# A change to a kernel

A Trainium2 kernel in raw Bass. Each change is traced through the code before it is run; then its result is given, and at the end why.

## The inputs

From the reference program:

~~~python
kernel_name = 'mk_prb_d1_jaxref_r8_8176f8'
_drawn_inputs = setup_inputs
def setup_inputs(seed: int=0):
    np.random.seed(seed)
    _w = jnp.asarray
    def _L0_attn_setup():
        import jax, jax.numpy as jnp
        import numpy as np
        B, S, D, H, DH = (4, 256, 128, 16, 64)
        SCALE = 1.0 / DH ** 0.5
        LN_EPS = 1e-05
        def _layer_norm(x, gamma, beta):
            mu = jnp.mean(x, axis=-1, keepdims=True)
            var = jnp.mean(jnp.square(x - mu), axis=-1, keepdims=True)
            return gamma * (x - mu) * jax.lax.rsqrt(var + LN_EPS) + beta
        key = jax.random.key(seed)
        ks = jax.random.split(key, 5)
        h = jax.random.normal(ks[0], (B, S, D), dtype=jnp.float32)
        Wq = SCALE * jax.random.normal(ks[1], (D, H * DH), dtype=jnp.float32)
        Wk = SCALE * jax.random.normal(ks[2], (D, H * DH), dtype=jnp.float32)
        Wv = SCALE * jax.random.normal(ks[3], (D, H * DH), dtype=jnp.float32)
        Wo = SCALE * jax.random.normal(ks[4], (H * DH, D), dtype=jnp.float32)
        gamma = jnp.ones((D,), dtype=jnp.float32)
        beta = jnp.zeros((D,), dtype=jnp.float32)
        return {'h': h, 'Wq': Wq, 'Wk': Wk, 'Wv': Wv, 'Wo': Wo, 'gamma': gamma, 'beta': beta}
    _L0_attn_in = _L0_attn_setup()
    def _L0_ffn_setup():
        import jax, jax.numpy as jnp
        import numpy as np
        D_MODEL, D_FF, N_EXPERTS, TOP_K = (128, 256, 8, 2)
        B, S = (2, 256)
        key = jax.random.key(seed)
        ks = jax.random.split(key, 6)
        sd = 1.0 / np.sqrt(D_MODEL)
        sf = 1.0 / np.sqrt(D_FF)
        return {'x': jax.random.normal(ks[0], (B, S, D_MODEL), jnp.float32), 'router_w': jax.random.normal(ks[1], (N_EXPERTS, D_MODEL), jnp.float32) * sd, 'gate_w': jax.random.normal(ks[2], (N_EXPERTS, D_MODEL, D_FF), jnp.float32) * sd, 'gate_b': jnp.zeros((N_EXPERTS, D_FF), jnp.float32), 'up_w': jax.random.normal(ks[3], (N_EXPERTS, D_MODEL, D_FF), jnp.float32) * sd, 'up_b': jnp.zeros((N_EXPERTS, D_FF), jnp.float32), 'down_w': jax.random.normal(ks[4], (N_EXPERTS, D_FF, D_MODEL), jnp.float32) * sf, 'down_b': jnp.zeros((N_EXPERTS, D_MODEL), jnp.float32)}
    _L0_ffn_in = _L0_ffn_setup()
    _d = {'L0_attn_h': _L0_attn_in['h'], 'L0_attn_Wq': _L0_attn_in['Wq'], 'L0_attn_Wk': _L0_attn_in['Wk'], 'L0_attn_Wv': _L0_attn_in['Wv'], 'L0_attn_Wo': _L0_attn_in['Wo'], 'L0_attn_gamma': _L0_attn_in['gamma'], 'L0_attn_beta': _L0_attn_in['beta'], 'L0_ffn_router_w': _L0_ffn_in['router_w'], 'L0_ffn_gate_w': _L0_ffn_in['gate_w'], 'L0_ffn_gate_b': _L0_ffn_in['gate_b'], 'L0_ffn_up_w': _L0_ffn_in['up_w'], 'L0_ffn_up_b': _L0_ffn_in['up_b'], 'L0_ffn_down_w': _L0_ffn_in['down_w'], 'L0_ffn_down_b': _L0_ffn_in['down_b']}
    _x0 = _d['L0_attn_h']
    _d['L0_attn_h'] = jax.random.normal(jax.random.fold_in(jax.random.key(seed), 1), (4, 512, 128), dtype=_x0.dtype)
    del _x0
    return _d
def setup_inputs(seed=0):
    import zlib
    import numpy as np
    out = dict(_drawn_inputs(seed))
    spreads = {'L0_attn_gamma': (1.0, 0.2),
     'L0_attn_beta': (0.0, 0.1),
     'L0_ffn_gate_b': (0.0, 0.339),
     'L0_ffn_up_b': (0.0, 0.336),
     'L0_ffn_down_b': (0.0, 0.1)}
    factors = {}
    for name, (base, spread) in spreads.items():
        noise = np.random.default_rng([zlib.crc32(name.encode()), seed]).standard_normal(out[name].shape)
        drawn = base * np.exp(spread * noise) if base else spread * noise
        out[name] = jnp.asarray(drawn.astype(out[name].dtype))
    for name, factor in factors.items():
        out[name] = (out[name] * factor).astype(out[name].dtype)
    return out
~~~

## The kernel

This version passes the check below. Parts that the changes do not touch are left out, as marked.

~~~python
from contextlib import ExitStack
import concourse.bass as bass
from concourse import mybir
ALU = mybir.AluOpType
ACT = mybir.ActivationFunctionType
AX = mybir.AxisListType
F32 = mybir.dt.float32
F32R = mybir.dt.float32r
I32 = mybir.dt.int32
U32 = mybir.dt.uint32
P = 128
B, S, D = 4, 512, 128
T = B * S
NT = T // P
TB = S // P
DH = 64
NP = 8
E = 8
F = 256
NF = F // P
TILES = 39
GROUPS = 10
# ... lines 23 to 35 stand in the diff
        def sem(name):
            return ctx.enter_context(nc.semaphore(name))
        ident = sb("ident", [P, P])
        ones = sb("ones", [P, P])
        ones_r = sb("ones_r", [P, P], F32R)
        pick = sb("pick", [P, TB])
        rest = sb("rest", [P, NT, D])
        xn = sb("xn", [P, NT, ROW])
        acc = sb("acc", [P, 3 * TB, D])
        gb = sb("gb", [P, 2, D])
        prob = sb("prob", [P, NT, E])
# ... lines 47 to 65 left out
        own = sb("own", [P, 2, E])
        sel = sb("sel", [P, 2, 4 * GROUPS])
        sel_r = sb("sel_r", [P, 4 * GROUPS], F32R)
        table = sb("table", [1, 4 * GROUPS], I32)
        pos = sb("pos", [P, 2, NT], U32)
        slot_cols = sb("slot_cols", [P, 2, NT, 2])
        wcol = sb("wcol", [P, 4 * GROUPS])
        home = sb("home", [P, 4 * GROUPS], U32)
# ... lines 74 to 81 stand in the diff
        v_now = sb("v_now", [P, TB, NP * P])
        k_hi = sb("k_hi", [P, 2, S], F32R)
        k_lo = sb("k_lo", [P, 2, S], F32R)
        q_hi = sb("q_hi", [P, 2, S], F32R)
        q_lo = sb("q_lo", [P, 2, S], F32R)
        shift = sb("shift", [P, 2, S], F32R)
        q_top = sb("q_top", [P, 2, P])
        psums = sb("psums", [P, 3, 2, S])
# ... lines 90 to 101 left out
        wqk_hi = nc.alloc_sbuf_tensor_at("wqk_hi", [P, 2, NP * P], F32R, offset=top - 4 * 16384)
        wqk_lo = nc.alloc_sbuf_tensor_at("wqk_lo", [P, 2, NP * P], F32R, offset=top - 4 * 16384 + 8192)
        xt_hi = nc.alloc_sbuf_tensor_at("xt_hi", [P, T], F32R, offset=top - 16384)
        xt_lo = nc.alloc_sbuf_tensor_at("xt_lo", [P, T], F32R, offset=top - 8192)
# ... lines 106 to 108 left out
        y_in = nc.alloc_sbuf_tensor_at("y_in", [P, 2, NT, D], F32, offset=top - 2 * 16384)
# ... lines 110 to 119 left out
        wqk = raw[:, 0:2 * NP * P].rearrange("p (a n) -> p a n", a=2)
        wv_in = raw[:, 2 * NP * P:3 * NP * P]
        zeros = psums[:, 2, :, :].rearrange("p h s -> p (h s)")[:, 0:4 * ROW].rearrange("p (k f) -> p k f", k=4)
        psum = ctx.enter_context(nc.psum_tensor("psum", [P, 8, 512], F32))
        sc_bank = 0
        k_bank, q_bank, v_bank, share_bank, o_bank, den_bank = 0, 1, 2, 3, 6, 7
        turned = psum[:, 4, 0:P]
        turn_bank = 5
# ... lines 128 to 136 stand in the diff
        wv_rounded = sem("wv_rounded")
        wv_split = sem("wv_split")
        wqk_rounded = sem("wqk_rounded")
        w_split = sem("w_split")
        w_split_all = sem("w_split_all")
        stat_step = sem("stat_step")
        var_ready = sem("var_ready")
        var_log = sem("var_log")
        root_ready = sem("root_ready")
        root_step = sem("root_step")
        scale_ready = sem("scale_ready")
        xn_ready = sem("xn_ready")
        xt_turned = sem("xt_turned")
        xt_hi_ready = sem("xt_hi_ready")
        xt_lo_ready = sem("xt_lo_ready")
# ... lines 152 to 157 stand in the diff
        route_step = sem("route_step")
        shifted = sem("shifted")
        marked = sem("marked")
        picked = sem("picked")
        exp_ready = sem("exp_ready")
        den_kept = sem("den_kept")
        weight_ready = sem("weight_ready")
        slots_ready = sem("slots_ready")
        counted = sem("counted")
        counts_kept = sem("counts_kept")
        table_ready = sem("table_ready")
        table_summed = sem("table_summed")
        table_kept = sem("table_kept")
        placed = sem("placed")
        weight_put = sem("weight_put")
# ... lines 173 to 178 stand in the diff
        bias_rounded = sem("bias_rounded")
        bias_split = sem("bias_split")
        qk_ready = sem("qk_ready")
        hi_ready = sem("hi_ready")
        lo_ready = sem("lo_ready")
        top_scores = sem("top_scores")
        top_ready = sem("top_ready")
        top_turned = sem("top_turned")
# ... lines 187 to 217 left out
        beta_added = sem("beta_added")
# ... lines 219 to 223 left out
        out_ready = sem("out_ready")
        stored = sem("stored")
        UNITS = NP * B
        LAST = UNITS - 1
        FIRST = [(t, 0) for t in range(TB)]
        def slices(u):
# ... lines 230 to 233 left out
            b, j = (u - 1) // NP, (u - 1) % NP
            if j < TB:
                return [(TB * b + j, 1, v_bank)] if b else []
            return [(TB * (b + 1) + j - TB, 0, v_bank)] if b + 1 < B else []
        def slices_before(u):
            return len(FIRST) + sum(len(slices(i)) for i in range(u))
        def bank_of_share(u):
            return share_bank if u + 4 < UNITS else k_bank
# ... lines 242 to 245 left out
        def att(b):
            tiles = slice(TB * b, TB * b + TB)
            return acc[:, tiles, :] if b < B - 1 else xn[:, tiles, 0:D]
        def att_tile(t):
            return acc[:, t, :] if t < (B - 1) * TB else xn[:, t, 0:D]
        def scatter_plan():
            order = [(b, slot, t) for b, slot in ((3, 0), (2, 0), (3, 1), (0, 0), (2, 1), (1, 0), (0, 1), (1, 1))
# ... lines 253 to 257 left out
        def _(pe):
            def turn(b, bank):
                for k in range(TB):
                    pe.wait_ge(xn_ready, TB * b + k + 1)
                    mm = pe.transpose(psum[:, bank, P * k:P * k + P], xn[:, TB * b + k, 0:D], ident[:, :])
                mm.then_inc(xt_turned, 1)
            def turn_rows():
                pe.wait_ge(rows_loaded, 48)
                pe.transpose(psum[:, share_bank, 64:64 + E], rows[:, :], ident[0:E, 0:E])
                for a in range(2):
                    mm = pe.matmul(psum[:, share_bank, 128 + D * a:128 + D * a + D], ones[0:1, :], grow[:, a, :],
                                   start=True, stop=True)
                mm.then_inc(rows_turned, 1)
            def project_v(t, half, bank):
                cols, tok = slice(512 * half, 512 * half + 512), slice(P * t, P * t + P)
                o = psum[:, bank, :]
                pe.matmul(o, xt_hi[:, tok], wv_hi[:, cols], start=True, stop=False)
                pe.matmul(o, xt_hi[:, tok], wv_lo[:, cols], start=False, stop=False)
                pe.matmul(o, xt_lo[:, tok], wv_hi[:, cols], start=False, stop=True).then_inc(v_ready, 1)
# ... lines 277 to 287 stand in the diff
                tok, cols = slice(S * b, S * b + S), slice(P * pair, P * pair + P)
                if pair == 0:
                    pe.wait_ge(*((xt_lo_ready, b + 1) if u else (xt_hi_ready, 1)))
                if u == 0:
                    pe.wait_ge(w_split, 2)
                if u == 2:
                    pe.wait_ge(w_split_all, 1)
                for which, bank in ((1, k_bank), (0, q_bank)):
                    o = psum[:, bank + 2 if u == 1 else bank, :]
                    pe.matmul(o, wqk_hi[:, which, cols], xt_hi[:, tok], start=True, stop=False)
                    pe.matmul(o, wqk_lo[:, which, cols], xt_hi[:, tok], start=False, stop=False)
                    if u == 0 and which:
                        pe.wait_ge(xt_lo_ready, 1)
                    pe.matmul(o, wqk_hi[:, which, cols], xt_lo[:, tok], start=False, stop=True).then_inc(qk_ready, 1)
            def scores_for_max(u, qt):
# ... lines 303 to 307 left out
                for h in range(2):
                    of = slice(DH * h, DH * h + DH)
                    mm = pe.matmul(psum[:, mx_bank(qt) + h, :], q_hi[of, par, P * qt:P * qt + P], k_hi[of, par, :],
                                   start=True, stop=True)
                mm.then_inc(top_scores, 1)
# ... lines 313 to 315 left out
            def scores(u, kt):
                par, keys = u % 2, slice(P * kt, P * kt + P)
                for n, (of_k, of_q) in enumerate(((k_hi, q_hi), (k_lo, q_hi), (k_hi, q_lo))):
                    for h in range(2):
                        of = slice(DH * h, DH * h + DH)
                        pe.matmul(psum[:, sc_bank + 2 * (kt % 2) + h, :], of_k[of, par, keys], of_q[of, par, :],
                                  start=(n == 0), stop=False)
            def scores_shift(u, kt):
                for h in range(2):
                    of = slice(DH * h, DH * h + DH)
                    mm = pe.matmul(psum[:, sc_bank + 2 * (kt % 2) + h, :], ones_r[of, :], shift[of, u % 2, :],
                                   start=False, stop=True)
                mm.then_inc(scores_ready, 1)
            def values(u, kt):
                pair, par = u % NP, u % 2
                o = psum[:, last_o_bank if last(u) else o_bank, :]
                for h in range(2):
                    at = P * pair + DH * h
                    mm = pe.matmul(o[DH * h:DH * h + DH, :], v_now[:, kt, at:at + DH],
                                   probs[:, par, kt, h, :], start=(kt == 0), stop=(kt == TB - 1))
                if kt == TB - 1:
                    mm.then_inc(pv_done, 1)
            def denominators(u):
                pe.wait_ge(sums_ready, u + 1)
                o = psum[:, last_den_bank if last(u) else den_bank, :]
                for h in range(2):
                    mm = pe.matmul(o[DH * h:DH * h + DH, :], ones[:, 0:DH], psums[:, u % 2, h, :],
                                   start=True, stop=True)
                mm.then_inc(den_ready, 1)
            def output_share(u, bank):
                pe.wait_ge(o_ready, u + 1)
                for t in range(TB):
                    mm = pe.matmul(psum[:, bank, P * t:P * t + P], o_norm[:, P * t:P * t + P],
                                   wo_sb[:, u % NP, :], start=True, stop=True)
                mm.then_inc(wo_ready, 1)
            def last_shares():
                pe.wait_ge(o_ready, LAST)
                pe.wait_ge(added, LAST - 1)
                for t in range(TB):
                    pe.matmul(psum[:, t, 0:D], o_norm[:, P * t:P * t + P], wo_sb[:, (LAST - 1) % NP, :],
                              start=True, stop=False)
                for t in range(TB):
                    if t % 2 == 0:
                        pe.wait_ge(o_ready, LAST + 1 + t // 2)
                    pe.matmul(psum[:, t, 0:D], o_raw[:, 1, P * t:P * t + P], wo_sb[:, LAST % NP, :],
                              start=False, stop=True).then_inc(wo_ready, 1)
            def unit(u):
                more = u + 1 < UNITS
                for kt in range(TB):
# ... lines 365 to 370 left out
                    if kt == 1:
# ... lines 372 to 375 left out
                        if u == 1:
                            pe.wait_ge(rows_kept, 3)
# ... lines 378 to 387 left out
                    if more:
                        if kt == 0:
                            if 3 <= u <= 5:
                                pe.wait_ge(xt_lo_ready, u - 1)
                            if u == 2 or 6 <= u <= 8:
                                pe.wait_ge(logits_kept, u - 4 if u > 2 else 1)
# ... lines 394 to 410 left out
                for n, (t, half, bank) in enumerate(slices(u)):
# ... lines 412 to 414 left out
                    project_v(t, half, bank)
# ... lines 416 to 424 left out
                if u == 1:
                    pe.wait_ge(rows_kept, 3)
                    route_logits(0, turn_bank)
                if 2 <= u <= 4:
                    turn(u - 1, turn_bank)
                if 5 <= u <= 7:
                    route_logits(u - 4, turn_bank)
# ... lines 432 to 441 left out
            def count_slots():
                pe.wait_ge(slots_ready, 1)
                chosen = routed[:, 3, :, :].rearrange("p t e -> p (t e)")
                pe.matmul(psum[:, turn_bank, 0:P], upper_ones[:, :], chosen, start=True, stop=True)
                pe.matmul(psum[:, turn_bank, P:2 * P], ones[:, :], chosen, start=True, stop=True).then_inc(counted, 1)
            def sum_table():
                pe.wait_ge(table_ready, 1)
                pe.matmul(psum[0:1, turn_bank, 0:4 * GROUPS], whose_r[:, :], sel_r[:, :], start=True, stop=True)\
                  .then_inc(table_summed, 1)
            def turn_group(g):
# ... lines 452 to 454 left out
                for k in range(4):
                    mm = pe.transpose(psum[:, in_bank, P * k:P * k + P], xs_in[:, g % 2, k, 0:D], ident[:, :])
                mm.then_inc(xs_turned, 1)
            def gate_up(i, e):
                g, o = i // 4, psum[:, gate_bank + i % 2, :]
                tok = slice(P * (i % 4), P * (i % 4) + P)
# ... lines 461 to 467 left out
                pe.matmul(o, xst_hi[:, g % 2, tok], of_hi, start=True, stop=False)
                pe.matmul(o, xst_hi[:, g % 2, tok], of_lo, start=False, stop=False)
                pe.matmul(o, xst_lo[:, g % 2, tok], of_hi, start=False, stop=False)
# ... lines 471 to 478 left out
            def turn_hidden(i):
# ... lines 480 to 482 left out
                for c in range(NF):
                    mm = pe.transpose(psum[:, hid_bank, P * c:P * c + P], hid[:, P * c:P * c + P], ident[:, :])
                mm.then_inc(hid_turned, 1)
            def down(i, e):
                pe.wait_ge(hid_kept, i + 1)
                for c in range(NF):
                    mm = pe.matmul(psum[:, y_bank + i % 4, 0:D], hid_t[:, i % 2, P * c:P * c + P],
                                   wd[c][:, bass.ds(e, 1), :].rearrange("p n d -> p (n d)"),
                                   start=False, stop=(c == NF - 1))
                mm.then_inc(down_ready, 1)
# ... lines 493 to 514 left out
            keep_warm(WARM)
            turn(0, turn_bank)
            keep_warm(FILL)
# ... lines 518 to 541 left out
        def _(act):
            def inverse_root(b):
                g = slice(TB * b, TB * b + TB)
# ... lines 545 to 548 left out
            def norm(b):
                act.wait_ge(scale_ready, b)
                for t in range(TB * b, TB * b + TB):
                    act.activation(xn[:, t, 0:D], rest[:, t, :], ACT.Identity, bias=small[:, 3, t:t + 1],
                                   scale=small[:, 2, t:t + 1]).then_inc(xn_ready, 1)
            def base_inverse_root(b):
                g = slice(TB * b, TB * b + TB)
                act.wait_ge(base_var, b + 1)
                act.activation(small[:, 5, g], small[:, 4, g], ACT.Ln).then_inc(base_log, 1)
                act.wait_ge(base_log, b + 1)
                act.activation(small[:, 6, g], small[:, 5, g], ACT.Exp, scale=-0.5).then_inc(base_root, 1)
            def round_w(e):
                act.wait_ge(w_loaded[e % 2], 32 * (e // 2) + 32)
# ... lines 562 to 571 stand in the diff
                act.wait_ge(xt_turned, b + 1)
                act.activation(xt_hi[:, S * b:S * b + S], psum[:, bank, :], ACT.Copy).then_inc(xt_hi_ready, 1)
            def keep_v(n, t, half, bank):
# ... lines 575 to 584 stand in the diff
                act.activation(k_hi[:, par, :], psum[:, k_bank + first, :], ACT.Copy).then_inc(hi_ready, 1)
                act.wait_ge(qk_ready, 2 * u + 2)
                act.activation(q_hi[:, par, :], psum[:, q_bank + first, :], ACT.Copy).then_inc(hi_ready, 1)
            def copy_output(u):
                act.wait_ge(pv_done, u + 1)
                act.activation(o_raw[:, u % 2, :], psum[:, o_bank, :], ACT.Copy).then_inc(o_copied, 1)
            def guess_inverse(u):
                act.wait_ge(den_ready, u + 1)
                if last(u):
# ... lines 594 to 597 left out
            def exponent(u, kt):
                act.wait_ge(scores_ready, 4 * u + kt + 1)
                bank = sc_bank + 2 * (kt % 2)
                act.activation(probs[:, u % 2, kt, :, :], psum[:, bank:bank + 2, :], ACT.Exp, scale=SCALE)\
                   .then_inc(probs_ready, 1)
            def unit(u):
# ... lines 604 to 609 left out
                for kt in range(TB):
                    exponent(u, kt)
                if u + 2 < UNITS:
                    upper(u + 2)
                for n, (t, half, bank) in enumerate(slices(u)):
                    if n:
                        keep_rows()
                    keep_v(slices_before(u) + n, t, half, bank)
# ... lines 618 to 623 stand in the diff
                    act.wait_ge(bias_split, 1)
                if u >= 1:
                    guess_inverse(u - 1)
                if u == HOST - 1:
                    round_group(0)
# ... lines 629 to 638 stand in the diff
                    inverse_root(u)
# ... lines 640 to 647 stand in the diff
                       .then_inc(counts_kept, 1)
                    act.activation(scan[:, 0, 8:, :].rearrange("p t e -> p (t e)"), psum[:, turn_bank, P:2 * P], ACT.Copy)\
                       .then_inc(counts_kept, 1)
                if u == 18:
                    act.wait_ge(table_summed, 1)
                    act.activation(table[:, :], psum[0:1, turn_bank, 0:4 * GROUPS], ACT.Copy).then_inc(table_kept, 1)
            def silu(i):
                act.wait_ge(gate_ready, i + 1)
# ... lines 656 to 658 left out
            def keep_hidden(i):
# ... lines 660 to 662 left out
                act.activation(hid_t[:, i % 2, :], psum[:, hid_bank, 0:2 * P], ACT.Copy).then_inc(hid_kept, 1)
            def round_group(g):
                act.wait_ge(xs_turned, g + 1)
                if g >= 2:
                    act.wait_ge(gate_ready, 4 * g - 4)
                act.activation(xst_hi[:, g % 2, :], psum[:, in_bank, :], ACT.Copy).then_inc(xst_hi_ready, 1)
            def experts():
                for i in range(TILES + 1):
                    if i < TILES:
                        silu(i)
                    if i % 4 == 1 and i // 4 + 1 < GROUPS:
                        round_group(i // 4 + 1)
# ... lines 675 to 689 stand in the diff
                unit(u)
            copy_output(LAST - 1)
            guess_inverse(LAST)
            base_inverse_root(B - 1)
        @block.vector
        def _(dve):
            step = 0
            def variances(b):
                nonlocal step
                dve.wait_ge(x_loaded[b], 16)
                for t in range(TB * b, TB * b + TB):
                    dve.bn_stats(stats[:, t, :], rest[:, t, :]).then_inc(stat_step, 1)
# ... lines 702 to 707 left out
                g = slice(TB * b, TB * b + TB)
                dve.tensor_scalar(small[:, 0, g], mv[:, g, 1], EPS, None, ALU.add).then_inc(var_ready, 1)
            def roots(b):
                nonlocal step
                dve.wait_ge(root_ready, b + 1)
                g = slice(TB * b, TB * b + TB)
# ... lines 714 to 722 left out
            def norm(b):
                for t in range(TB * b, TB * b + TB):
                    dve.scalar_tensor_tensor(out=xn[:, t, 0:D], in0=rest[:, t, :], scalar=mv[:, t, 0:1],
                                             in1=small[:, 2, t:t + 1].to_broadcast([P, D]),
                                             op0=ALU.subtract, op1=ALU.mult).then_inc(xn_ready, 1)
            def lower_xt(b, bank):
                dve.wait_ge(xt_hi_ready, b + 1)
                dve.tensor_tensor(xt_lo[:, S * b:S * b + S], psum[:, bank, :],
# ... lines 731 to 738 stand in the diff
                dve.wait_ge(hi_ready, 2 * u + 2 - which)
                dve.tensor_tensor(lo[:, par, :], psum[:, bank, :], hi[:, par, :].bitcast(F32), ALU.subtract)\
                   .then_inc(lo_ready, 1)
            def maximum(u, qt):
                dve.wait_ge(top_scores, 4 * u + qt + 1)
                tops = q_top[:, u % 2, :].rearrange("p (h t) -> p h t", h=2)
                dve.tensor_reduce(tops[:, :, qt], psum[:, mx_bank(qt):mx_bank(qt) + 2, :], AX.X, ALU.max)\
                   .then_inc(top_ready, 1)
# ... lines 747 to 757 left out
            def invert_more(u):
                dve.wait_ge(inv_ready, 2 * u + 1)
                dve.scalar_tensor_tensor(out=inv_den[:, :], in0=inv_den[:, :], scalar=2.0, in1=guess[:, :],
                                         op0=ALU.subtract, op1=ALU.mult).then_inc(inv_ready, 1)
            def unit(u):
                more = u + 1 < UNITS
                if u == HOST:
                    experts()
                if more:
# ... lines 767 to 773 stand in the diff
                    lower(u + 2, 0)
                if more:
                    set_shift(u + 1)
                if u == 0:
                    keep_router_rest()
                if u >= 2:
                    add_share(u - 2, bank_of_share(u - 2))
                if u >= 1:
                    invert(u - 1)
# ... lines 783 to 788 stand in the diff
                    keep_weights(0)
                    lower_group(0)
                if u in (10, 18, 26):
                    base_variances((u - 10) // 8)
                if u == 8:
                    dve.wait_ge(logits_kept, B)
                    dve.tensor_reduce(per_token[:, 0, :], prob[:, :, :], AX.X, ALU.max).then_inc(marked, 1)
                if 9 <= u <= 11:
# ... lines 797 to 802 left out
            def add_share(u, bank):
                b = u // NP
# ... lines 805 to 807 left out
                if u == NP * (B - 1):
                    for slot in range(2):
                        dve.wait_ge(scattered[b][slot], 16 * TB)
                so_far = att(b) if u % NP else xn[:, TB * b:TB * b + TB, 0:D]
                dve.tensor_tensor(att(b), so_far, psum[:, bank, :].rearrange("p (t d) -> p t d", t=TB),
                                  ALU.subtract).then_inc(added, 1)
            done = 0
            def base_variances(b):
                nonlocal done
                g = slice(TB * b, TB * b + TB)
                dve.wait_ge(added, NP * b + NP)
# ... lines 819 to 826 left out
            def base_roots(first, last):
                nonlocal done
                g = slice(TB * first, TB * last + TB)
# ... lines 830 to 839 left out
            def centre(t):
                dve.scalar_tensor_tensor(out=att_tile(t), in0=att_tile(t), scalar=mv[:, t, 0:1], in1=gb[:, 0, :],
                                         op0=ALU.subtract, op1=ALU.mult).then_inc(scaled, 1)
            def finish(t):
                dve.wait_ge(scaled, t + 1)
                dve.scalar_tensor_tensor(out=rest[:, t, :], in0=att_tile(t), scalar=small[:, 6, t:t + 1],
                                         in1=rest[:, t, :], op0=ALU.mult, op1=ALU.add).then_inc(out_ready, 1)
            def sum_y(b):
                dve.wait_ge(y_loaded[b], 32)
                dve.wait_ge(beta_added, B)
                part = rest[:, TB * b:TB * b + TB, :]
                for slot in range(2):
                    if slot:
                        dve.wait_ge(y_summed, 2 * (B - 1 - b) + 1)
                    elif b < B - 1:
                        dve.wait_ge(out_ready, TB * b + TB)
                    dve.tensor_tensor(part, part, y_in[:, slot, TB * b:TB * b + TB, :], ALU.add).then_inc(y_summed, 1)
            def last_norm():
# ... lines 858 to 860 left out
                for half in range(2):
                    cols = slice(256 * half, 256 * half + 256)
                    dve.tensor_tensor(o_raw[:, 1, cols], psum[:, last_o_bank, cols], inv_den[:, cols], ALU.mult)\
                       .then_inc(o_ready, 1)
            def last_rows():
                first, done_at = (B - 1) * TB, done
                g = slice(first, NT)
                def add(t):
                    dve.wait_ge(wo_ready, LAST + t)
                    dve.tensor_tensor(att_tile(first + t), att_tile(first + t), psum[:, t, 0:D], ALU.subtract)\
# ... lines 871 to 890 left out
                dve.wait_ge(base_root, B)
                half, root, product = (small[:, n, g] for n in (4, 6, 7))
                dve.scalar_tensor_tensor(out=product, in0=half, scalar=-0.5, in1=root, op0=ALU.mult, op1=ALU.mult)\
# ... lines 894 to 903 left out
            def lower_group(g):
                dve.wait_ge(xst_hi_ready, g + 1)
                dve.tensor_tensor(xst_lo[:, g % 2, :], psum[:, in_bank, :], xst_hi[:, g % 2, :].bitcast(F32),
                                  ALU.subtract).then_inc(xst_lo_ready, 1)
# ... lines 908 to 925 left out
            def experts():
                base_roots(0, 2)
                for i in range(TILES + 2):
# ... lines 929 to 933 left out
                    if i >= 2:
                        keep_y(i - 2)
                    if 5 <= i < 17:
                        centre(i - 5)
                    if i == 17:
                        dve.wait_ge(beta_added, B)
                    if 17 <= i < 29:
                        finish(i - 17)
# ... lines 942 to 952 stand in the diff
            dve.wait_ge(pick_made, 2)
            for t in range(TB):
                maximum(0, t)
            lower(1, 1)
            set_shift(0)
            lower(1, 0)
            for u in range(UNITS):
                unit(u)
# ... lines 961 to 965 left out
        def _(pool):
# ... lines 967 to 989 left out
            def norm_scales(b):
                g = slice(TB * b, TB * b + TB)
# ... lines 992 to 1004 left out
            def split(e):
                pool.wait_ge(w_rounded, e + 1)
                pool.tensor_tensor(w_lo[:, e, :], stage[:, e % 2, :], w_hi[:, e, :].bitcast(F32), ALU.subtract)\
# ... lines 1008 to 1021 left out
            logit, power, slot0, slot1 = prob[:, :, :], routed[:, 2, :, :], routed[:, 0, :, :], routed[:, 1, :, :]
# ... lines 1023 to 1025 left out
            def mark_first():
                pool.wait_ge(marked, 1)
                pool.tensor_tensor(routed[:, 0, :, :], logit, spread(best), ALU.subtract).then_inc(shifted, 1)
# ... lines 1029 to 1031 left out
            def first_slot():
                pool.wait_ge(marked, 2)
                pool.wait_ge(exp_ready, 1)
                ordered(pool.tensor_tensor(slot0, chosen, spread(mark), ALU.subtract))
# ... lines 1036 to 1038 left out
            def mark_second():
                pool.wait_ge(marked, 3)
                ordered(pool.tensor_tensor(chosen, chosen, spread(second), ALU.subtract))
                ordered(pool.tensor_scalar(chosen, chosen, 0.0, None, ALU.is_equal))
                pool.tensor_tensor(chosen, chosen, first_of, ALU.mult).then_inc(picked, 1)
            def second_slot():
                pool.wait_ge(marked, 4)
                ordered(pool.tensor_tensor(slot1, chosen, spread(mark), ALU.subtract))
# ... lines 1047 to 1051 left out
            def count_up():
# ... lines 1053 to 1058 left out
                ordered(pool.tensor_tensor(filled[:, :, :], scan[:, 0, NT + 7, :].unsqueeze(2).to_broadcast([P, E, NT]),
                                           steps128[:, :].unsqueeze(1).to_broadcast([P, E, NT]), ALU.subtract))
# ... lines 1061 to 1082 left out
            def tell_tiles():
# ... lines 1084 to 1089 left out
                pool.tensor_tensor(sel_r[:, :], sel[:, 0, :], sel[:, 1, :], ALU.subtract).then_inc(table_ready, 1)
            def set_weights(b):
                g = slice(TB * b, TB * b + TB)
                pool.wait_ge(scattered[b][0], 16 * TB)
                pool.tensor_scalar(xn[:, g, D:], slot_cols[:, 1, g, :], 0.0, None, ALU.add).then_inc(weight_put, 1)
            def scatter(b, slot, t):
                if slot == 0 and t == 3 * TB:
                    pool.wait_ge(placed, 1)
                    pool.wait_ge(zeroed, 16 * GROUPS)
                if slot == 1 and t % TB == 0:
                    set_weights(b)
                    pool.wait_ge(weight_put, (3, 4, 2, 1)[b])
                pool.indirect_dma_start(out=xs[:, :], out_offset=bass.IndirectOffsetOnAxis(ap=pos[:, slot, t:t + 1], axis=0),
                                        in_=xn[:, t, :], in_offset=None).then_inc(scattered[b][slot], 16)
# ... lines 1104 to 1110 left out
            def extra(u):
# ... lines 1112 to 1128 left out
                if 17 <= u <= HOST - 2:
                    for b, slot, t in scatter_plan()[u - 17]:
                        scatter(b, slot, t)
            def add_beta():
                pool.wait_ge(xn_ready, NT)
                for b in range(B):
                    part = rest[:, TB * b:TB * b + TB, :]
                    pool.tensor_tensor(part, part, gb[:, 1, :].unsqueeze(1).to_broadcast([P, TB, D]), ALU.add)\
                        .then_inc(beta_added, 1)
# ... lines 1138 to 1145 left out
            pool.wait_ge(zeros_made, 1)
            pool.memset(zeros[:, :, D + 1], float(4 * T)).then_inc(zeros_made, 1)
            pool.wait_ge(const_made, 5)
            pool.tensor_tensor(pick[:, :], ident[:, 0:TB], ident[:, DH:DH + TB], ALU.add).then_inc(pick_made, 1)
            pool.wait_ge(pick_made, 1)
            pool.tensor_scalar(pick[:, :], pick[:, :], -1.0, None, ALU.mult).then_inc(pick_made, 1)
            def split_wv(half):
                cols = slice(512 * half, 512 * half + 512)
# ... lines 1154 to 1162 stand in the diff
            pool.tensor_tensor(wqk_lo[:, :, 2 * P:], wqk[:, :, 2 * P:], wqk_hi[:, :, 2 * P:].bitcast(F32), ALU.subtract)\
                .then_inc(w_split_all, 1)
            pool.memset(upper_ones[:, :], 1.0).then_inc(const_made, 1)
            pool.memset(bias_r[:, :].bitcast(F32), 0.0).then_inc(const_made, 1)
            pool.memset(is_lo[:, :], -1.0).then_inc(const_made, 1)
            pool.wait_ge(const_made, 8)
            pool.affine_select(out=upper_ones[:, :], in_=upper_ones[:, :], compare_op=ALU.is_gt, fill=0.0,
                               base=0, pattern=[[1, P]], channel_multiplier=-1).then_inc(const_made, 1)
# ... lines 1171 to 1178 left out
            for slot in range(2):
                pool.iota(slot_cols[:, slot, :, 1], [[P, NT]], base=T * slot, channel_multiplier=1,
# ... lines 1181 to 1197 left out
            for u in range(UNITS):
# ... lines 1199 to 1203 left out
                        send_y(i)
                if 2 <= u <= 4:
                    norm_scales(u - 1)
                first_sums(u)
                if u == 0:
                    pool.wait_ge(zeroed, 16 * GROUPS)
                other_sums(u)
                if u == 0:
# ... lines 1212 to 1217 stand in the diff
                sp.dma_start(stage[:, e % 2, 0:F], gate_w[e, :, :]).then_inc(w_loaded[e % 2], 16)
                sp.dma_start(stage[:, e % 2, F:2 * F], up_w[e, :, :]).then_inc(w_loaded[e % 2], 16)
            def load_group(g):
                if g >= 2:
                    sp.wait_ge(xs_turned, g - 1)
                    sp.wait_ge(wcol_kept, g - 1)
                sp.dma_start(xs_in[:, g % 2, :, :], xs[4 * P * g:4 * P * g + 4 * P, :].rearrange("(k p) f -> p k f", p=P))\
                  .then_inc(xs_loaded[g % 2], 16)
            def load_y(b):
# ... lines 1227 to 1241 stand in the diff
                sp.dma_start(bias_in[row:row + E, F:2 * F], up_b).then_inc(bias_loaded, 16)
                sp.dma_start(bias_in[row:row + E, 2 * F:], down_b).then_inc(bias_loaded, 16)
            load_expert(0)
            load_expert(1)
            sp.wait_ge(zeros_made, 2)
            for g in range(GROUPS):
                sp.dma_start(xs[4 * P * g:4 * P * g + 4 * P, :].rearrange("(k p) f -> p k f", p=P), zeros)\
                  .then_inc(zeroed, 16)
            for e in range(2, E):
                sp.wait_ge(w_parted, e - 1)
                load_expert(e)
            sp.wait_ge(qk_ready, 4 * NP)
            for c in range(NF):
                sp.dma_start(wd[c][:, :, :], down_w[:, P * c:P * c + P, :].rearrange("e p d -> p e d")).then_inc(wd_loaded, 16)
            sp.wait_ge(qk_ready, 2 * UNITS)
            for b in range(B):
                for slot in range(2):
                    sp.wait_ge(scattered[b][slot], 16 * TB)
            for g in range(GROUPS):
                load_group(g)
            for n in range(4):
                sp.wait_ge(y_sent[n], 16 * len(range(n, TILES, 4)))
            sp.wait_ge(gate_ready, TILES)
            for b in (3, 2, 1, 0):
                load_y(b)
# ... lines 1267 to 1277 stand in the diff
        'L0_ffn_down_b']
_OUTS = [((4, 512, 128), 'float32')]
def kernel(**inputs):
    import numpy as _np
    import concourse.bacc as _bacc
    from concourse import mybir as _mybir
    from concourse.bass_utils import run_bass_kernel_spmd as _run
    nc = _bacc.Bacc("TRN2", target_bir_lowering=False, num_devices=1)
# ... lines 1286 to 1297 left out
~~~

## The check

Each version is built for the chip and then run in the instruction-level simulator with its race detector on. The run must end, and the outputs must be finite and agree with the reference within bounds. A version can fail by a data race, a semaphore race, a deadlock, NaN or inf, wrong values, a read of memory that it has not written, or a refusal by the build. The simulator fills memory that was never written with NaN and refuses most reads of bytes that still belong to an earlier tile.

## Change 1, to the kernel above

~~~diff
--- before.py
+++ after.py
@@ -23,13 +23,13 @@
 ROW = D + 2
 HOST = 30
 EPS = 1e-5
-WARM = 22
-FILL = 5
+WARM = 15
+FILL = 4
 SCALE = DH ** -0.5
 def layer_kernel(nc: bass.Bass, x, wq, wk, wv, wo, gamma, beta, router_w,
                  gate_w, gate_b, up_w, up_b, down_w, down_b, out):
-    xr = x.rearrange("b (t p) d -> p (b t) d", p=P)
-    outr = out.rearrange("b (t p) d -> p (b t) d", p=P)
+    xr = x.rearrange("b (p t) d -> p b t d", p=P)
+    outr = out.rearrange("b (p t) d -> p b t d", p=P)
     with ExitStack() as ctx:
         def sb(name, shape, dt=F32):
             return ctx.enter_context(nc.sbuf_tensor(name, shape, dt))
@@ -74,8 +74,7 @@
         small = sb("small", [P, 8, NT])
         stats = sb("stats", [P, NT, 6])
         mv = sb("mv", [P, NT, 2])
-        rw_hi = sb("rw_hi", [P, E], F32R)
-        rw_lo = sb("rw_lo", [P, E], F32R)
+        rw_parts = sb("rw_parts", [P, 2, E], F32R)
         wv_hi = sb("wv_hi", [P, NP * P], F32R)
         wv_lo = sb("wv_lo", [P, NP * P], F32R)
         wo_sb = sb("wo_sb", [P, NP, D])
@@ -128,9 +127,9 @@
         last_o_bank, last_den_bank = 5, 4
         gate_bank, in_bank, hid_bank, y_bank = 0, 2, 3, 4
         x_loaded = [sem(f"x_loaded{b}") for b in range(B)]
-        wv_loaded = sem("wv_loaded")
+        wv_loaded = [sem(f"wv_loaded{half}") for half in range(2)]
         rows_loaded = sem("rows_loaded")
-        wqk_loaded = sem("wqk_loaded")
+        wqk_loaded = [sem(f"wqk_loaded{n}") for n in range(2)]
         wo_loaded = sem("wo_loaded")
         const_made = sem("const_made")
         pick_made = sem("pick_made")
@@ -152,6 +151,7 @@
         rows_turned = sem("rows_turned")
         rows_kept = sem("rows_kept")
         logits_ready = sem("logits_ready")
+        logits_begun = sem("logits_begun")
         logits_kept = sem("logits_kept")
         v_ready = sem("v_ready")
         v_kept = sem("v_kept")
@@ -173,6 +173,7 @@
         scattered = [[sem(f"scattered{b}_{slot}") for slot in range(2)] for b in range(B)]
         y_loaded = [sem(f"y_loaded{b}") for b in range(B)]
         y_summed = sem("y_summed")
+        first_summed = sem("first_summed")
         zeroed = sem("zeroed")
         zeros_made = sem("zeros_made")
         bias_loaded = sem("bias_loaded")
@@ -277,11 +278,10 @@
             def route_logits(b, bank):
                 pe.wait_ge(xt_lo_ready, b + 1)
                 for t in range(TB * b, TB * b + TB):
-                    at = E * (t % TB)
-                    o, tok = psum[:, bank, at:at + E], slice(P * t, P * t + P)
-                    pe.matmul(o, xt_hi[:, tok], rw_hi[:, :], start=True, stop=False)
-                    pe.matmul(o, xt_hi[:, tok], rw_lo[:, :], start=False, stop=False)
-                    mm = pe.matmul(o, xt_lo[:, tok], rw_hi[:, :], start=False, stop=True)
+                    at, tok = 2 * E * (t % TB), slice(P * t, P * t + P)
+                    both = rw_parts[:, :, :].rearrange("p a e -> p (a e)")
+                    pe.matmul(psum[:, bank, at:at + 2 * E], xt_hi[:, tok], both, start=True, stop=False)
+                    mm = pe.matmul(psum[:, bank, at:at + E], xt_lo[:, tok], rw_parts[:, 0, :], start=False, stop=True)
                 mm.then_inc(logits_ready, 1)
             def project(u):
                 b, pair = u // NP, u % NP
@@ -562,10 +562,11 @@
                 act.activation(w_hi[:, e, :], stage[:, e % 2, :], ACT.Copy).then_inc(w_rounded, 1)
             def round_wv(half):
                 cols = slice(512 * half, 512 * half + 512)
+                act.wait_ge(wv_loaded[half], 16)
                 act.activation(wv_hi[:, cols], wv_in[:, cols], ACT.Copy).then_inc(wv_rounded, 1)
             def keep_rows():
                 act.wait_ge(rows_turned, 1)
-                act.activation(rw_hi[:, :], psum[:, share_bank, 64:64 + E], ACT.Copy).then_inc(rows_kept, 1)
+                act.activation(rw_parts[:, 0, :], psum[:, share_bank, 64:64 + E], ACT.Copy).then_inc(rows_kept, 1)
                 act.activation(gb[:, :, :].rearrange("p a n -> p (a n)"), psum[:, share_bank, 128:128 + 2 * D], ACT.Copy)\
                    .then_inc(rows_kept, 1)
             def copy_xt(b, bank):
@@ -575,10 +576,6 @@
                 act.wait_ge(v_ready, n + 1)
                 act.activation(v_now[:, t % TB, 512 * half:512 * half + 512], psum[:, bank, :], ACT.Copy)\
                    .then_inc(v_kept, 1)
-            def keep_logits(b, bank):
-                act.wait_ge(logits_ready, b + 1)
-                act.activation(prob[:, TB * b:TB * b + TB, :].rearrange("p t e -> p (t e)"),
-                               psum[:, bank, 0:TB * E], ACT.Copy).then_inc(logits_kept, 1)
             def upper(u):
                 par, first = u % 2, 2 if u == 1 else 0
                 act.wait_ge(qk_ready, 2 * u + 1)
@@ -618,6 +615,8 @@
                 if u == 0:
                     act.wait_ge(bias_loaded, 96)
                     act.activation(bias_part[:, :], bias_in[:, :], ACT.Copy).then_inc(bias_rounded, 1)
+                if u in (11, 19, 27):
+                    base_inverse_root((u - 11) // 8)
                 if 2 <= u <= 4:
                     norm(u - 1)
                 if u == 1:
@@ -629,10 +628,6 @@
                     act.preload_act_table_set("silu_and_others")
                 if 2 <= u <= 4:
                     copy_xt(u - 1, turn_bank)
-                if u == 1:
-                    keep_logits(0, turn_bank)
-                if 5 <= u <= 7:
-                    keep_logits(u - 4, turn_bank)
                 if u < E:
                     round_w(u)
                 if 1 <= u <= 3:
@@ -640,8 +635,6 @@
                 if u == 9:
                     act.wait_ge(shifted, 1)
                     act.activation(routed[:, 2, :, :], routed[:, 0, :, :], ACT.Exp).then_inc(exp_ready, 1)
-                if u in (10, 18, 26):
-                    base_inverse_root((u - 10) // 8)
                 if u == 13:
                     act.wait_ge(counted, 1)
                     act.activation(rank[:, :, :].rearrange("p t e -> p (t e)"), psum[:, turn_bank, 0:P], ACT.Copy)\
@@ -675,15 +668,13 @@
                     if i >= 1:
                         keep_hidden(i - 1)
                 act.preload_act_table_set("natural_log_exp_and_others")
-            act.dma_start(wv_in, wv).then_inc(wv_loaded, 16)
             act.preload_act_table_set("natural_log_exp_and_others")
             inverse_root(0)
-            act.wait_ge(wv_loaded, 16)
             round_wv(0)
-            round_wv(1)
             copy_xt(0, turn_bank)
             upper(0)
             upper(1)
+            round_wv(1)
             for n, (t, half) in enumerate(FIRST):
                 keep_v(n, t, half, n % 2)
             for u in range(UNITS):
@@ -731,8 +722,15 @@
                                   xt_hi[:, S * b:S * b + S].bitcast(F32), ALU.subtract).then_inc(xt_lo_ready, 1)
             def keep_router_rest():
                 dve.wait_ge(rows_kept, 2)
-                dve.tensor_tensor(rw_lo[:, :], psum[:, share_bank, 64:64 + E], rw_hi[:, :].bitcast(F32), ALU.subtract)\
+                dve.tensor_tensor(rw_parts[:, 1, :], psum[:, share_bank, 64:64 + E], rw_parts[:, 0, :].bitcast(F32), ALU.subtract)\
                    .then_inc(rows_kept, 1)
+            def keep_logits(b, bank):
+                dve.wait_ge(logits_ready, b + 1)
+                parts = psum[:, bank, 0:TB * 2 * E].rearrange("p (t a e) -> p t a e", t=TB, a=2)
+                dve.tensor_copy(prob[:, TB * b:TB * b + TB, :], parts[:, :, 0, :]).then_inc(logits_begun, 1)
+                dve.wait_ge(logits_begun, b + 1)
+                dve.tensor_tensor(prob[:, TB * b:TB * b + TB, :], prob[:, TB * b:TB * b + TB, :], parts[:, :, 1, :], ALU.add)\
+                   .then_inc(logits_kept, 1)
             def lower(u, which):
                 par, bank = u % 2, (k_bank if which else q_bank) + (2 if u == 1 else 0)
                 hi, lo = (k_hi, k_lo) if which else (q_hi, q_lo)
@@ -767,7 +765,7 @@
                     for qt in range(TB):
                         maximum(u + 1, qt)
                 if last(u):
-                    for b in (3, 2, 1, 0):
+                    for b in (3, 2, 1):
                         sum_y(b)
                 if u + 2 < UNITS:
                     lower(u + 2, 1)
@@ -783,6 +781,10 @@
                     invert_more(u - 1)
                 if 2 <= u <= 4:
                     lower_xt(u - 1, turn_bank)
+                if u == 1:
+                    keep_logits(0, turn_bank)
+                if 5 <= u <= 7:
+                    keep_logits(u - 4, turn_bank)
                 if 1 <= u <= 3:
                     variances(u)
                 if u == HOST - 1:
@@ -942,11 +944,6 @@
             variances(0)
             roots(0)
             norm(0)
-            dve.wait_ge(wqk_loaded, 32)
-            dve.tensor_copy(wqk_hi[:, :, 0:2 * P], wqk[:, :, 0:2 * P]).then_inc(w_split, 1)
-            dve.wait_ge(w_split, 1)
-            dve.tensor_tensor(wqk_lo[:, :, 0:2 * P], wqk[:, :, 0:2 * P], wqk_hi[:, :, 0:2 * P].bitcast(F32),
-                              ALU.subtract).then_inc(w_split, 1)
             lower_xt(0, turn_bank)
             lower(0, 1)
             lower(0, 0)
@@ -1154,9 +1151,13 @@
                 pool.wait_ge(wv_rounded, half + 1)
                 pool.tensor_tensor(wv_lo[:, cols], wv_in[:, cols], wv_hi[:, cols].bitcast(F32), ALU.subtract)\
                     .then_inc(wv_split, 1)
-            pool.wait_ge(w_split, 2)
+            pool.wait_ge(wqk_loaded[0], 32)
+            pool.tensor_scalar(wqk_hi[:, :, 0:2 * P], wqk[:, :, 0:2 * P], 0.0, None, ALU.add).then_inc(w_split, 1)
+            pool.wait_ge(w_split, 1)
+            pool.tensor_tensor(wqk_lo[:, :, 0:2 * P], wqk[:, :, 0:2 * P], wqk_hi[:, :, 0:2 * P].bitcast(F32), ALU.subtract)\
+                .then_inc(w_split, 1)
             split_wv(0)
-            pool.wait_ge(wqk_loaded, 32)
+            pool.wait_ge(wqk_loaded[1], 32)
             pool.tensor_scalar(wqk_hi[:, :, 2 * P:], wqk[:, :, 2 * P:], 0.0, None, ALU.add).then_inc(wqk_rounded, 1)
             split_wv(1)
             pool.wait_ge(wqk_rounded, 1)
@@ -1212,6 +1213,14 @@
                     split_biases()
                 extra(u)
             normalise(LAST - 1)
+            pool.wait_ge(y_loaded[0], 32)
+            pool.wait_ge(beta_added, B)
+            pool.wait_ge(out_ready, TB)
+            for slot in range(2):
+                if slot:
+                    pool.wait_ge(first_summed, 1)
+                pool.tensor_tensor(rest[:, 0:TB, :], rest[:, 0:TB, :], y_in[:, slot, 0:TB, :], ALU.add)\
+                    .then_inc(first_summed, 1)
         @block.sync
         def _(sp):
             def load_expert(e):
@@ -1227,15 +1236,22 @@
                 for slot in range(2):
                     sp.dma_start(y_in[:, slot, TB * b:TB * b + TB, :], ysr[slot, :, TB * b:TB * b + TB, :])\
                       .then_inc(y_loaded[b], 16)
-            sp.dma_start(rest[:, 0:TB, :], xr[:, 0:TB, :]).then_inc(x_loaded[0], 16)
-            sp.dma_start(wqk[:, 0, :], wq).then_inc(wqk_loaded, 16)
-            sp.dma_start(wqk[:, 1, :], wk).then_inc(wqk_loaded, 16)
+            def load_x(b):
+                sp.dma_start(rest[:, TB * b:TB * b + TB, :], xr[:, b, :, :]).then_inc(x_loaded[b], 16)
+            def load_wqk(n, cols):
+                sp.dma_start(wqk[:, 0, cols], wq[:, cols]).then_inc(wqk_loaded[n], 16)
+                sp.dma_start(wqk[:, 1, cols], wk[:, cols]).then_inc(wqk_loaded[n], 16)
+            load_x(0)
+            load_wqk(0, slice(0, 2 * P))
+            for half in range(2):
+                cols = slice(512 * half, 512 * half + 512)
+                sp.dma_start(wv_in[:, cols], wv[:, cols]).then_inc(wv_loaded[half], 16)
+            load_wqk(1, slice(2 * P, NP * P))
             sp.dma_start(rows[:, :], router_w).then_inc(rows_loaded, 16)
             sp.dma_start(grow[:, 0, :], gamma.rearrange("(a n) -> a n", a=1)).then_inc(rows_loaded, 16)
             sp.dma_start(grow[:, 1, :], beta.rearrange("(a n) -> a n", a=1)).then_inc(rows_loaded, 16)
             for b in range(1, B):
-                sp.dma_start(rest[:, TB * b:TB * b + TB, :], xr[:, TB * b:TB * b + TB, :])\
-                  .then_inc(x_loaded[b], 16)
+                load_x(b)
             sp.dma_start(wo_sb[:, :, :], wo.rearrange("(n f) d -> f n d", f=P)).then_inc(wo_loaded, 16)
             for row in (0, E):
                 sp.dma_start(bias_in[row:row + E, 0:F], gate_b).then_inc(bias_loaded, 16)
@@ -1267,11 +1283,13 @@
             for b in (2, 1, 0, 3):
                 n = TB if b < B - 1 else TB // 2
                 for t in range(TB * b, TB * b + TB, n):
-                    if b < B - 1:
+                    if b == 0:
+                        sp.wait_ge(first_summed, 2)
+                    elif b < B - 1:
                         sp.wait_ge(y_summed, 2 * (B - b))
                     else:
                         sp.wait_ge(out_ready, t + n)
-                    sp.dma_start(outr[:, t:t + n, :], rest[:, t:t + n, :]).then_inc(stored, 16)
+                    sp.dma_start(outr[:, b, t - TB * b:t - TB * b + n, :], rest[:, t:t + n, :]).then_inc(stored, 16)
             sp.wait_ge(stored, 16 * (B + 1))
 _INS = ['L0_attn_h', 'L0_attn_Wq', 'L0_attn_Wk', 'L0_attn_Wv', 'L0_attn_Wo', 'L0_attn_gamma', 'L0_attn_beta',
         'L0_ffn_router_w', 'L0_ffn_gate_w', 'L0_ffn_gate_b', 'L0_ffn_up_w', 'L0_ffn_up_b', 'L0_ffn_down_w',
~~~

### Trace

1. The hunks, in order.
- `WARM` 22→15, `FILL` 5→4. `xr`/`outr` become `"b (p t) d -> p b t d"`.
- `rw_hi`, `rw_lo` become `rw_parts` [P,2,E], F32R.
- `wv_loaded` and `wqk_loaded` become lists of two. New semaphores: `logits_begun`, `first_summed`.
- `route_logits`: per tile a 16-column matmul, then an 8-column one, in `turn_bank` (5).
- ACT: `round_wv` waits per half; `keep_rows` writes `rw_parts[:, 0, :]`; `keep_logits` leaves; `base_inverse_root` moves from u=10,18,26 to 11,19,27; `round_wv(1)` follows `upper(1)`; the `wv` load goes.
- DVE: `keep_router_rest` writes `rw_parts[:, 1, :]`, `keep_logits` arrives at u=1,5,6,7, `sum_y` runs for 3,2,1 only, and the first split of `wqk` goes.
- Pool: takes that split and sums y for b=0 at its end.
- SP: loads x by batch, `wqk` by column part, `wv` by half; stores by batch, b=0 on `first_summed`.

2. Token layout. With p=128 and S=512, t counts 4. `xr[:, b, :, :]` is [128,4,128], matching `rest[:, 4b:4b+4, :]`. Tile k, row p now holds token 4p+k of batch b, not 128k+p. Are any later steps sensitive to position? Printed attention has no mask: scores run over all 512 keys, and `v_now` kt uses the same columns of `xt` as the keys. Routing ids come from the iota over (t, p), internal to the kernel. The store `outr[:, b, t - TB*b : t - TB*b + n, :]` has indices 0:4 for b<3, and 0:2 and 2:4 for b=3, inverting the load. The permutation cancels; counts of stores stay 3+2=5, so `16 * (B + 1)` = 80 holds.

3. Initial loads. `load_wqk(0, 0:256)` issues two DMAs, so `wqk_loaded[0]` reaches 32; `load_wqk(1, 256:1024)` gives `wqk_loaded[1]` = 32. Pool waits 32 on each, the full total, so no partial mix can meet either. Each `wv_loaded[half]` gets 16 from one DMA, and `round_wv(half)` waits 16. Pool's read of `wv_in` is covered through `wv_rounded` half+1, which follows ACT's wait. SP has no wait before these loads.

4. First split of `wqk`. Pool writes `wqk_hi[:, :, 0:256]`, increments `w_split` to 1, waits 1, subtracts, increments to 2. PE `project(0)` waits 2; `project(1)` reads columns 128:256, inside the part. `project(2)` waits `w_split_all`, which follows columns 256 onward. The removed DVE block carried a wait on `wqk_loaded`; do later DVE lines need it? `lower_xt` waits `xt_hi_ready`, `lower` waits `hi_ready`; neither reads `wqk`. Operands are SBUF, and the same `tensor_scalar` form to F32R already serves the other columns.

5. Does `round_wv(1)` after `upper(1)` close a cycle? ACT: `round_wv(0)` (wv_rounded 1), `copy_xt(0)`, `upper(0)`, `upper(1)` waiting `qk_ready` 3 and 4. PE `project(0)` and `project(1)` need `w_split` 2, `xt_hi_ready` 1, `xt_lo_ready` 1. Pool gives `w_split` 2 before `split_wv(0)`. DVE gives `xt_lo_ready` 1 once `xt_hi` exists. Pool stops at `split_wv(1)` for `wv_rounded` 2, but none of those conditions needs it. `FIRST` is `(t, 0)` only, half 0. The PE prelude (lines 518 to 541) is left out, so a wait for `wv_split` 2 before `project(1)` cannot be excluded or assumed. On the printed lines the chain ends.

6. What overlays `raw`? Its allocation is left out. The late readers, `split_wv(1)` and the w_split_all subtraction, are on Pool in that order, so a writer guarded by `w_split_all` still follows `split_wv(1)`'s issue; the deciding overwrite guards are not printed.

7. Router parts. ACT writes part 0 (rows_kept 1), gb (2); DVE waits 2, writes part 1 (3); PE waits 3 at u=1. Both halves are written before the 16-column read.

8. `route_logits` arithmetic. Tile t: at = 16·(t%4) = 0,16,32,48. The `start=True` matmul clears the bank's bits, overwrites 16 columns and sets their bits; the `start=False` matmul adds `xt_lo·hi` onto columns at..at+8. The next tile's start clears bits, but the earlier tile gets no more additions. No `stop=True` matmul writes the columns at+8..at+16; the Trainium skill's PSUM page says last_mm behaves as 0x0 and has no observable effect on hardware, and the data stay. Result: hi·hi + lo·hi in the first 8, hi·lo in the other 8, the same three products as before.

9. `keep_logits` on DVE. It waits `logits_ready` b+1; `psum[:, 5, 0:64]` viewed (t a e) = 4·2·8 fits. Copy of a=0 to `prob`, `logits_begun` b+1, wait b+1, add a=1. The add has one SBUF and one PSUM input, legal for VectorE, fp32 output in SBUF. Same-engine dependence is closed by `dve.wait_ge(logits_begun, b + 1)`. Calls b=0,1,2,3 come at u=1,5,6,7.

10. Could DVE and PE wait on each other there? DVE at u=1 arrives after `invert_more(0)`, at the place where u=2..4 run `lower_xt(u-1)`. PE runs `route_logits(0)` at u=1 where u=2..4 run `turn(u-1)`. The pairing has the same position on both queues. PE then waits `logits_kept` 1 at u=2, kt=0, and 2,3,4 at u=6,7,8. DVE's u=2 begins after its `keep_logits`, so the value arrives without needing PE's unit 2. The u=8 wait for 4 is met by u=7. Bank 5 is next turned at u=2 end, after `logits_kept`; ACT's next touches there follow that turn.

11. ACT's `base_inverse_root` at 11, 19, 27 waits `base_var` 1,2,3 from DVE u=10,18,26. The printed consumers are later: `base_roots(0, 2)` in `experts()` at u=30. The call for b=3 stays last. Both uses are before `silu_and_others` is preloaded.

12. `y_summed`. DVE calls b=3,2,1: slot-1 waits 1,3,5, total 6. SP waits 4 for b=2 and 6 for b=1: reachable. Is 8 awaited elsewhere? Lines 871 to 890 and 894 to 903 are left out; no printed line asks for it.

13. Pool's sum for b=0. It waits `y_loaded[0]` 32 (two DMAs), `beta_added` 4, `out_ready` 4; `finish(0..3)` gives the latter at i=17..20, after which DVE does not touch `rest[:, 0:4]`. Slot 1 waits `first_summed` 1. SP stores on 2. Does `y_loaded[0]` depend on Pool work behind this? SP needs `y_sent` and `gate_ready` 39; `send_y` sits in Pool's unit loop, already passed. No printed cycle.

14. `WARM` and `FILL` only shorten warm-up. The additions make four semaphores beyond the old set (one each for the two lists, `logits_begun`, `first_summed`), and `rw_parts` takes the same 64 bytes per partition.

15. Weighing. No fault follows from a printed line. The riskiest new access is DVE's read of bank 5 in `keep_logits`, ordered by `logits_ready` before and by PE's `logits_kept` wait after. What remains is in unprinted lines: the PE prelude, guards on `raw`, and a possible `y_summed` wait. The forecast is that the version passes.

Verdict before the run: it passes the check (chance of passing: 82 in 100).

### Result

The version passed the check. It also gave the right result on a Trainium2 chip.

## Why change 1 passed

A near version failed with a semaphore race:

~~~text
SemaphoreRace: Pool (I-6609) waits for semaphore $107 wqk_loaded >= 32, which can be met by SP (I-7460) (incremented it to 16), SP (I-7461) (incremented it to 32) and also by SP (I-7464) (incremented it to 48), SP (I-7465) (incremented it to 64): on hardware the wait may pass after either.
~~~

From that version to this one:

~~~diff
--- before.py
+++ after.py
@@ -130,5 +130,5 @@
         wv_loaded = [sem(f"wv_loaded{half}") for half in range(2)]
         rows_loaded = sem("rows_loaded")
-        wqk_loaded = sem("wqk_loaded")
+        wqk_loaded = [sem(f"wqk_loaded{n}") for n in range(2)]
         wo_loaded = sem("wo_loaded")
         const_made = sem("const_made")
@@ -1152,5 +1152,5 @@
                 pool.tensor_tensor(wv_lo[:, cols], wv_in[:, cols], wv_hi[:, cols].bitcast(F32), ALU.subtract)\
                     .then_inc(wv_split, 1)
-            pool.wait_ge(wqk_loaded, 32)
+            pool.wait_ge(wqk_loaded[0], 32)
             pool.tensor_scalar(wqk_hi[:, :, 0:2 * P], wqk[:, :, 0:2 * P], 0.0, None, ALU.add).then_inc(w_split, 1)
             pool.wait_ge(w_split, 1)
@@ -1158,5 +1158,5 @@
                 .then_inc(w_split, 1)
             split_wv(0)
-            pool.wait_ge(wqk_loaded, 64)
+            pool.wait_ge(wqk_loaded[1], 32)
             pool.tensor_scalar(wqk_hi[:, :, 2 * P:], wqk[:, :, 2 * P:], 0.0, None, ALU.add).then_inc(wqk_rounded, 1)
             split_wv(1)
@@ -1239,13 +1239,13 @@
             def load_x(b):
                 sp.dma_start(rest[:, TB * b:TB * b + TB, :], xr[:, b, :, :]).then_inc(x_loaded[b], 16)
-            def load_wqk(cols):
-                sp.dma_start(wqk[:, 0, cols], wq[:, cols]).then_inc(wqk_loaded, 16)
-                sp.dma_start(wqk[:, 1, cols], wk[:, cols]).then_inc(wqk_loaded, 16)
+            def load_wqk(n, cols):
+                sp.dma_start(wqk[:, 0, cols], wq[:, cols]).then_inc(wqk_loaded[n], 16)
+                sp.dma_start(wqk[:, 1, cols], wk[:, cols]).then_inc(wqk_loaded[n], 16)
             load_x(0)
-            load_wqk(slice(0, 2 * P))
+            load_wqk(0, slice(0, 2 * P))
             for half in range(2):
                 cols = slice(512 * half, 512 * half + 512)
                 sp.dma_start(wv_in[:, cols], wv[:, cols]).then_inc(wv_loaded[half], 16)
-            load_wqk(slice(2 * P, NP * P))
+            load_wqk(1, slice(2 * P, NP * P))
             sp.dma_start(rows[:, :], router_w).then_inc(rows_loaded, 16)
             sp.dma_start(grow[:, 0, :], gamma.rearrange("(a n) -> a n", a=1)).then_inc(rows_loaded, 16)
~~~

The easiest place to break is the load of `wqk`, now four transfers instead of two, with Pool starting once the first 256 columns are in. `load_wqk(0, slice(0, 2 * P))` gives `wqk_loaded[0]` two increments of 16, and `pool.wait_ge(wqk_loaded[0], 32)` needs both. `load_wqk(1, slice(2 * P, NP * P))` does the same on `wqk_loaded[1]`. Each wait takes the full total of its semaphore, so no other transfer can meet it.

The near version put all four transfers on one `wqk_loaded`. SP issued I-7460, I-7461, I-7464 and I-7465 with no wait among them, and the message names the pair: Pool I-6609 waiting for 32, which I-7460 and I-7461 or also I-7464 and I-7465 can meet. Its later wait for 64 was the full total and is not named. The rule comes from the message and from the Trainium skill's DMA page: issue order on one queue does not give completion order, and transfers in flight that share a semaphore can fill each other's count. On a chip Pool could then likely have split columns not yet landed; that is not run.

The version that passed the simulator also gave the right result on the chip.

The trace in hindsight. The forecast was right. Step 3 decided it: it counted 32 on each `wqk_loaded` and noted that each wait takes the full total. The near version's message confirms that this is the danger, though step 15 ranked the read of bank 5 higher.

Step 11 is false in "Both uses are before `silu_and_others` is preloaded": three calls, at u = 11, 19 and 27, come before it, and the fourth, for b=3, comes after `experts()`.

Steps 5, 6 and 12 left doubts on unprinted lines: a wait in the PE prelude, the guards on `raw`, and a wait on `y_summed`. The passing run settles that none of them fails the check.

To carry over. When a load is cut into more DMAs so that a consumer can start early, check that each wait takes the full total of its semaphore over all transfers in flight; a wait for part of the total needs a semaphore of its own, unless the increments it does not count are ordered after the wait or after the increments it counts.
